# A change to a kernel

A Trainium2 kernel in Tile for eight cores. Each change is traced through the code before it is run; then its result is given, and at the end why.

## The inputs

From the reference program:

~~~python
kernel_name = 'mk_adj_resnorm_d2_adj_r2_8fed75'
_drawn_inputs = setup_float32
def setup_float32(seed: int=0):
    np.random.seed(seed)
    _w = jnp.asarray
    def _rec_inputs():
        import jax
        import jax.numpy as jnp
        _gk = jax.random.key(0)
        x = -0.0005207 + 1.001 * jax.random.normal(jax.random.fold_in(_gk, 1), (8192, 128), jnp.float32)
        _a = jax.random.bernoulli(jax.random.fold_in(_gk, 2), 0.000976562, (8192, 8192))
        _a = jnp.logical_or(_a, jnp.eye(8192, dtype=bool))
        _af = _a.astype(jnp.float32)
        _af = _af * jax.random.uniform(jax.random.fold_in(_gk, 3), (8192, 8192), jnp.float32, 0.05, 1)
        adj = _af
        return (x, adj)
    x, adj = _rec_inputs()
    def _L0_gnn_setup():
        import jax, jax.numpy as jnp
        import numpy as np
        IN_DIM = 128
        OUT_DIM = 128
        N = 8192
        key = jax.random.key(0)
        k_x, k_adj, k_w, k_b = jax.random.split(key, 4)
        x = jax.random.normal(k_x, (N, IN_DIM), dtype=jnp.float32)
        adj = jax.random.uniform(k_adj, (N, N), dtype=jnp.float32)
        bound = 1.0 / np.sqrt(2 * IN_DIM)
        W = jax.random.uniform(k_w, (OUT_DIM, 2 * IN_DIM), dtype=jnp.float32, minval=-bound, maxval=bound)
        b = jax.random.uniform(k_b, (OUT_DIM,), dtype=jnp.float32, minval=-bound, maxval=bound)
        return {'x': x, 'adj': adj, 'W': W, 'b': b}
    _L0_gnn_all = _L0_gnn_setup()
    _L0_gnn_in = {k: v for k, v in _L0_gnn_all.items() if k in ('W', 'b')}
    del _L0_gnn_all
    def _L1_gnn_setup():
        import jax, jax.numpy as jnp
        import numpy as np
        ALPHA = 0.1
        N, F = (8192, 128)
        key = jax.random.key(0)
        k1, k2, k3 = jax.random.split(key, 3)
        x = jax.random.normal(k1, (N, F), dtype=jnp.float32)
        adj = jax.random.uniform(k2, (N, N), dtype=jnp.float32)
        h = jax.random.normal(k3, (N, F), dtype=jnp.float32)
        return {'x': x, 'adj': adj, 'h': h}
    _L1_gnn_all = _L1_gnn_setup()
    _L1_gnn_in = {k: v for k, v in _L1_gnn_all.items() if k in ('h',)}
    del _L1_gnn_all
    return {'x': x, 'adj': adj, 'L0_gnn_W': _L0_gnn_in['W'], 'L0_gnn_b': _L0_gnn_in['b'], 'L1_gnn_h': _L1_gnn_in['h']}
def setup_float32(seed=0):
    import zlib
    import numpy as np
    out = dict(_drawn_inputs(seed))
    spreads = {}
    factors = {}
    for name, (base, spread) in spreads.items():
        noise = np.random.default_rng([zlib.crc32(name.encode()), seed]).standard_normal(out[name].shape)
        drawn = base * np.exp(spread * noise) if base else spread * noise
        out[name] = jnp.asarray(drawn.astype(out[name].dtype))
    for name, factor in factors.items():
        out[name] = (out[name] * factor).astype(out[name].dtype)
    return out
def setup_inputs():
    return {k: jnp.asarray(v).astype(jnp.bfloat16) for k, v in setup_float32(0).items()}
~~~

## The kernel

This version passes the check below.

~~~python
from collections import deque
from contextlib import ExitStack
from concourse import bass, mybir
from concourse.masks import make_identity
FP = mybir.dt.float32
BF = mybir.dt.bfloat16
ALU = mybir.AluOpType
ACT = mybir.ActivationFunctionType
ENG = mybir.EngineType
GROUPS = [list(range(8))]
EPS = 1e-5
NQ = 8
FG = ((0, 1), (2, 3), (4, 5), (6,), (7,))
BANK = ((0, 0), (0, 1), (1, 0), (1, 1), (2, 0), (2, 1), (1, 2), (3, 0))
FGOF = {q: g for g, qs in enumerate(FG) for q in qs}
HN = 4
PREFETCH = 3
MM = 0.066
X1_WAIT, X1_LAST = 6.5, 5.0
def pace():
    t, ts = 4.0, []
    for n in range(4 * NQ):
        ts.append(t)
        t += 3.2 if n < 3 else 1.6
        if n > 8 and n % 4 == 0:
            t += 0.75
    return ts
def input_shard_spec():
    return {
        "adj": (("core_a", "core_b"), None),
        "L1_gnn_h": (("core_a", "core_b"), None),
    }
def kernel(tc, ins, outs):
    nc = tc.nc
    x, adj, W, b, h = (ins[k] for k in ("x", "adj", "L0_gnn_W", "L0_gnn_b", "L1_gnn_h"))
    out = outs[0]
    pid = nc.sync.partition_id()
    blk = pid // 2
    half = pid % 2
    apid = nc.scalar.partition_id()
    with (
        tc.sbuf_pool(name="const", bufs=1) as cpool,
        tc.sbuf_pool(name="wk", bufs=2) as wk,
        tc.psum_pool(name="pacc", bufs=1) as pacc,
        tc.manual_schedule(engines={ENG.PE, ENG.DVE, ENG.Activation, ENG.SP, ENG.Pool}),
    ):
        idb = cpool.tile([128, 128], BF, name="idb")
        make_identity(nc, idb[:])
        ones = cpool.tile([1, 128], BF, name="ones")
        nc.gpsimd.memset(ones[:], 1.0)
        epst = cpool.tile([128, 1], FP, name="epst")
        nc.gpsimd.memset(epst[:], EPS)
        warm = cpool.tile([128, 1], FP, name="warm")
        nc.scalar.activation(warm[:], epst[:], ACT.Sqrt, bias=epst[:])
        wsb = cpool.tile([128, 256], BF, name="wsb")
        bsb = cpool.tile([1, 128], BF, name="bsb")
        xown = cpool.tile([128, 8, 128], BF, name="xown")
        hsb = cpool.tile([128, 8, 128], BF, name="hsb")
        wT = cpool.tile([128, 2, 128], BF, name="wT")
        xT = cpool.tile([128, 8, 128], BF, name="xT")
        adjT = [cpool.tile([128, 32, 128], FP, name=f"adjT{q}") for q in range(NQ)]
        x1all = [cpool.tile([128, 8, 128], BF, name=f"x1all{q}") for q in range(NQ)]
        x1t = cpool.tile([128, 8, 128], FP, name="x1t")
        adjv = adj[:, :].rearrange("(p b k) (a g m) -> b k a g p m", p=128, b=2, a=4, g=4)
        xv = x[:, :].rearrange("(a p k) d -> a p k d", a=4, k=16)
        hv = h[:, :].rearrange("(p b k) d -> b p k d", b=2, k=8)
        def ln_stats(y, n):
            st = wk.tile([128, n, 6], FP, name=f"st{n}")
            mv = wk.tile([128, n, 2], FP, name=f"mv{n}")
            rs = wk.tile([128, n, 1], FP, name=f"rs{n}")
            for k in range(n):
                nc.vector.bn_stats(st[:, k, :], y[:, k, :])
            for k in range(n):
                nc.vector.bn_aggr(mv[:, k, :], st[:, k, :])
            nc.scalar.activation(rs[:], mv[:, :, 1:2], ACT.Sqrt, bias=epst[:])
            return mv, rs
        def ln_norm(y, mv, rs, dst, n):
            nc.vector.reciprocal(rs[:], rs[:])
            for k in range(n):
                nc.vector.tensor_scalar(dst[:, k, :], y[:, k, :], mv[:, k, 0:1], rs[:, k, 0:1],
                                        ALU.subtract, ALU.mult)
        acc = [pacc.tile([128, 4, 128], FP, name=f"acc{i}") for i in range(4)]
        def blockT(q, a, kk):
            return adjT[q][:, a * 8 + kk // 2, :].bitcast(BF).rearrange("p (i e) -> p e i", e=2)[:, kk % 2, :]
        scr = acc[3][:, 3, :]
        todo = sorted(((rc, kc, a) for rc in range(NQ) for kc in range(NQ) for a in range(4)),
                      key=lambda u: (FGOF[u[0]], u[1], u[0], u[2]))
        started, laid, avail = set(), set(), {}
        clk = {"pe": 0.0}
        def l1_mm(rc, kc, a):
            bank, i = BANK[rc]
            for r in (2 * a, 2 * a + 1):
                nc.tensor.matmul(acc[bank][:, i, :], lhsT=blockT(rc, a, 8 * (r % 2) + kc),
                                 rhs=x1all[kc][:, r, :], start=bank not in started,
                                 stop=(kc == NQ - 1 and r == 7), skip_group_check=True)
                started.add(bank)
            clk["pe"] += 2 * MM
        def l1_until(t, most=1000):
            while clk["pe"] < t and most:
                most -= 1
                u = next((u for u in todo if (u[0], u[2]) in laid and clk["pe"] >= avail.get(u[1], 1e9)), None)
                if u is None:
                    nxt = min((v for v in avail.values() if v > clk["pe"]), default=t)
                    clk["pe"] = min(t, nxt)
                else:
                    todo.remove(u)
                    l1_mm(*u)
        st8 = {}
        def send(cc, i, dst, mine):
            inc = cc.remote_dma_broadcast_einops(dst, mine, remote_sem=cc.sems[i], repeat="R p f -> S p R f")
            cc.wait_inc(cc.sems[i], inc, acquire=[dst])
        def epi_a(q):
            y = wk.tile([128, 1, 128], FP, name="y1")
            nc.vector.scalar_tensor_tensor(y[:, 0, :], st8["wp"][:], 0.0, xown[:, q, :], ALU.max, ALU.add)
            st8["ln"] = (y, *ln_stats(y, 1))
        def epi_b(q):
            x1 = wk.tile([128, 1, 128], BF, name="x1")
            ln_norm(*st8["ln"], x1, 1)
            send(st8["cc"], q, x1all[q][:], x1[:, 0, :])
            if q < HN:
                nc.gpsimd.tensor_copy(x1t[:, q, :], x1[:, 0, :])
            else:
                nc.gpsimd.tensor_add(x1t[:, q, :], x1t[:, q, :], x1[:, 0, :])
        with (
            tc.sbuf_pool(name="xp", bufs=1) as xpool,
            tc.sbuf_pool(name="nat", bufs=4) as npool,
            tc.collective(replica_groups=GROUPS, shared_outs=[t[:] for t in x1all], sems=NQ) as cc,
        ):
            st8["cc"] = cc
            nats = deque()
            def load_x(a):
                nc.sync.dma_start(out=xall[:, a].rearrange("p k d -> p (k d)"),
                                  in_=xv[a].rearrange("p k d -> p (k d)"))
            def load(n):
                if n >= 4 * NQ:
                    return
                q, a = n // 4, n % 4
                if 0 < n < 4:
                    load_x(n)
                nt = npool.tile([128, 4, 512], BF, name="nat")
                nc.sync.dma_start(
                    out=nt[:],
                    in_=adjv[bass.ds(half, 1), q, a].rearrange("b g (c v) m -> (b g) c v m", v=4))
                nats.append(nt)
                if n == 0:
                    load_x(0)
                if n == 2:
                    nc.sync.dma_start(out=wsb[:], in_=W[:, :])
                    nc.sync.dma_start(out=bsb[:], in_=b[:].unsqueeze(0))
                if n == 16:
                    nc.sync.dma_start(out=hsb[:].rearrange("p k d -> p (k d)"),
                                      in_=hv[bass.ds(half, 1)].rearrange("b p k d -> p (b k d)"))
            xall = xpool.tile([128, 4, 16, 128], BF, name="xall")
            for n in range(PREFETCH):
                load(n)
            ts = pace()
            def dummy(k):
                for _ in range(k):
                    nc.tensor.matmul(scr, lhsT=idb[:], rhs=idb[:], start=True, stop=True)
            later = {}
            for n in range(4 * NQ):
                q, a = n // 4, n % 4
                if a == 0:
                    hps = pacc.tile([128, 128], FP, name="hps", tag="hps", bufs=2)
                load(n + PREFETCH)
                nt = nats.popleft()
                nc.vector.transpose(
                    adjT[q][:, a * 8:a * 8 + 8, :].rearrange("p s (t v) -> p v s t", v=4),
                    nt[:].bitcast(FP).rearrange("p v (t s) -> p v s t", s=8))
                l1_until(ts[n])
                if n == 3:
                    nc.scalar.copy(xown[:].rearrange("p k d -> p (k d)"),
                                   xall[:].rearrange("p a k d -> p (a k d)")[:, bass.ds(apid * 1024, 1024)])
                    for gg in range(2):
                        px = pacc.tile([128, 4, 128], BF, name="px", tag="misc", bufs=2)
                        for k in range(4):
                            nc.tensor.transpose(px[:, k, :], xown[:, gg * 4 + k, :], idb[:])
                        nc.scalar.copy(xT[:, gg * 4:(gg + 1) * 4, :], px[:])
                if n == 2:
                    pw = pacc.tile([128, 4, 128], BF, name="pw", tag="misc", bufs=2)
                    for k in range(2):
                        nc.tensor.transpose(pw[:, k, :], wsb[:, k * 128:(k + 1) * 128], idb[:])
                    nc.scalar.copy(wT[:], pw[:, 0:2, :])
                if n < 6:
                    dummy(8 if n else 24)
                for kk in range(16):
                    nc.tensor.matmul(hps[:], lhsT=xall[:, a, kk, :], rhs=blockT(q, a, kk),
                                     start=(a == 0 and kk == 0), stop=(a == 3 and kk == 15))
                clk["pe"] = max(clk["pe"], ts[n]) + 16 * MM
                laid.add((q, a))
                if n == 18:
                    h01 = xpool.tile([128, 8, 128], FP, name="h01")
                    nc.gpsimd.tensor_scalar(h01[:], hsb[:], 0.1, None, ALU.mult)
                    nc.gpsimd.tensor_add(x1t[:, 0:HN, :], x1t[:, 0:HN, :], h01[:, 0:HN, :])
                    nc.gpsimd.tensor_copy(x1t[:, HN:, :], h01[:, HN:, :])
                for act in later.pop(n, ()):
                    act()
                if a == 3:
                    hT = wk.tile([128, 128], BF, name="hT")
                    nc.scalar.copy(hT[:], hps[:])
                    wp = pacc.tile([128, 128], FP, name="wp", tag="misc", bufs=2)
                    nc.tensor.matmul(wp[:], lhsT=xT[:, q, :], rhs=wT[:, 0, :], start=True, stop=False)
                    nc.tensor.matmul(wp[:], lhsT=ones[:], rhs=bsb[:], start=False, stop=False)
                    l1_until(clk["pe"] + 0.3)
                    nc.tensor.matmul(wp[:], lhsT=hT[:], rhs=wT[:, 1, :], start=False, stop=True)
                    clk["pe"] += 0.4
                    st8["wp"] = wp
                    avail[q] = clk["pe"] + (X1_WAIT if q < NQ - 1 else X1_LAST)
                    later[n + 1] = [lambda q=q: epi_a(q)]
                    later[n + 2] = [lambda q=q: epi_b(q)]
            for n in sorted(later):
                for act in later[n]:
                    act()
            l1_until(avail[NQ - 1])
        with ExitStack() as ostack, tc.sbuf_pool(name="og", bufs=1) as opool:
            ov = out[:, :].rearrange("(a p b k) d -> b p a (k d)", a=4, b=2, k=8)
            ogs = [opool.tile([128, 8, len(qs), 128], BF, name=f"og{g}") for g, qs in enumerate(FG)]
            cc = ostack.enter_context(tc.collective(replica_groups=GROUPS, shared_outs=[t[:] for t in ogs], sems=len(FG)))
            for g, qs in enumerate(FG):
                n, k0 = len(qs), qs[0]
                for u in [u for u in todo if u[0] in qs]:
                    l1_mm(*u)
                y = wk.tile([128, n, 128], FP, name=f"y{n}")
                nc.vector.scalar_tensor_tensor(y[:], acc[BANK[k0][0]][:, BANK[k0][1]:BANK[k0][1] + n, :], 0.9, x1t[:, k0:k0 + n, :],
                                               ALU.mult, ALU.add)
                mv, rs = ln_stats(y, n)
                o = wk.tile([128, n, 128], BF, name=f"o{n}")
                ln_norm(y, mv, rs, o, n)
                og = ogs[g]
                send(cc, g, og[:].rearrange("p r k d -> p r (k d)"), o[:].rearrange("p k d -> p (k d)"))
                for bb in range(2):
                    nc.sync.dma_start(out=ov[bb, :, :, k0 * 128:(k0 + n) * 128],
                                      in_=og[:].rearrange("p (a b) k d -> b p a (k d)", b=2)[bb])
~~~

## The check

Each version is built for the chip and then run in the instruction-level simulator with its race detector on. The run must end, and the outputs must be finite and agree with the reference within bounds. A version can fail by a data race, a semaphore race, a deadlock, NaN or inf, wrong values, a read of memory that it has not written, or a refusal by the build. The simulator fills memory that was never written with NaN and refuses most reads of bytes that still belong to an earlier tile. Tile gives a tile its slot at its first write; tiles of one tag take their slots in the order in which the code first writes them, while other ready work may be reordered; a deadlock over slots is found when the kernel is built.

## Change 1, to the kernel above

~~~diff
--- before.py
+++ after.py
@@ -16,7 +16,7 @@
 HN = 4
 PREFETCH = 3
 MM = 0.066
-X1_WAIT, X1_LAST = 6.5, 5.0
+X1_WAIT, X1_LAST = 5.8, 3.8
 def pace():
     t, ts = 4.0, []
     for n in range(4 * NQ):
@@ -48,10 +48,8 @@
         make_identity(nc, idb[:])
         ones = cpool.tile([1, 128], BF, name="ones")
         nc.gpsimd.memset(ones[:], 1.0)
-        epst = cpool.tile([128, 1], FP, name="epst")
-        nc.gpsimd.memset(epst[:], EPS)
-        warm = cpool.tile([128, 1], FP, name="warm")
-        nc.scalar.activation(warm[:], epst[:], ACT.Sqrt, bias=epst[:])
+        mhalf = cpool.tile([128, 2], FP, name="mhalf")
+        nc.gpsimd.memset(mhalf[:], -0.5)
         wsb = cpool.tile([128, 256], BF, name="wsb")
         bsb = cpool.tile([1, 128], BF, name="bsb")
         xown = cpool.tile([128, 8, 128], BF, name="xown")
@@ -67,22 +65,22 @@
         def ln_stats(y, n):
             st = wk.tile([128, n, 6], FP, name=f"st{n}")
             mv = wk.tile([128, n, 2], FP, name=f"mv{n}")
-            rs = wk.tile([128, n, 1], FP, name=f"rs{n}")
             for k in range(n):
                 nc.vector.bn_stats(st[:, k, :], y[:, k, :])
             for k in range(n):
                 nc.vector.bn_aggr(mv[:, k, :], st[:, k, :])
-            nc.scalar.activation(rs[:], mv[:, :, 1:2], ACT.Sqrt, bias=epst[:])
-            return mv, rs
-        def ln_norm(y, mv, rs, dst, n):
-            nc.vector.reciprocal(rs[:], rs[:])
+            return mv
+        def ln_norm(y, mv, dst, n):
+            rs = wk.tile([128, n, 1], FP, name=f"rs{n}")
+            nc.gpsimd.tensor_scalar(rs[:], mv[:, :, 1:2], EPS, None, ALU.add)
+            nc.gpsimd.tensor_tensor(rs[:], rs[:], mhalf[:, 0:n].unsqueeze(2), ALU.pow)
             for k in range(n):
-                nc.vector.tensor_scalar(dst[:, k, :], y[:, k, :], mv[:, k, 0:1], rs[:, k, 0:1],
-                                        ALU.subtract, ALU.mult)
+                nc.gpsimd.tensor_scalar(dst[:, k, :], y[:, k, :], mv[:, k, 0:1], rs[:, k, :], ALU.subtract, ALU.mult)
         acc = [pacc.tile([128, 4, 128], FP, name=f"acc{i}") for i in range(4)]
         def blockT(q, a, kk):
             return adjT[q][:, a * 8 + kk // 2, :].bitcast(BF).rearrange("p (i e) -> p e i", e=2)[:, kk % 2, :]
         scr = acc[3][:, 3, :]
+        wps = [pacc.tile([128, 4, 128], FP, name=f"wp{i}") for i in range(2)]
         todo = sorted(((rc, kc, a) for rc in range(NQ) for kc in range(NQ) for a in range(4)),
                       key=lambda u: (FGOF[u[0]], u[1], u[0], u[2]))
         started, laid, avail = set(), set(), {}
@@ -111,8 +109,8 @@
             cc.wait_inc(cc.sems[i], inc, acquire=[dst])
         def epi_a(q):
             y = wk.tile([128, 1, 128], FP, name="y1")
-            nc.vector.scalar_tensor_tensor(y[:, 0, :], st8["wp"][:], 0.0, xown[:, q, :], ALU.max, ALU.add)
-            st8["ln"] = (y, *ln_stats(y, 1))
+            nc.vector.scalar_tensor_tensor(y[:, 0, :], wps[q // 4][:, q % 4, :], 0.0, xown[:, q, :], ALU.max, ALU.add)
+            st8["ln"] = (y, ln_stats(y, 1))
         def epi_b(q):
             x1 = wk.tile([128, 1, 128], BF, name="x1")
             ln_norm(*st8["ln"], x1, 1)
@@ -135,15 +133,13 @@
                 if n >= 4 * NQ:
                     return
                 q, a = n // 4, n % 4
-                if 0 < n < 4:
+                if n < 4:
                     load_x(n)
                 nt = npool.tile([128, 4, 512], BF, name="nat")
                 nc.sync.dma_start(
                     out=nt[:],
                     in_=adjv[bass.ds(half, 1), q, a].rearrange("b g (c v) m -> (b g) c v m", v=4))
                 nats.append(nt)
-                if n == 0:
-                    load_x(0)
                 if n == 2:
                     nc.sync.dma_start(out=wsb[:], in_=W[:, :])
                     nc.sync.dma_start(out=bsb[:], in_=b[:].unsqueeze(0))
@@ -172,17 +168,17 @@
                     nc.scalar.copy(xown[:].rearrange("p k d -> p (k d)"),
                                    xall[:].rearrange("p a k d -> p (a k d)")[:, bass.ds(apid * 1024, 1024)])
                     for gg in range(2):
-                        px = pacc.tile([128, 4, 128], BF, name="px", tag="misc", bufs=2)
+                        px = acc[gg][:].rearrange("p k d -> p (k d)").bitcast(BF).rearrange("p (k d) -> p k d", k=8)
                         for k in range(4):
                             nc.tensor.transpose(px[:, k, :], xown[:, gg * 4 + k, :], idb[:])
-                        nc.scalar.copy(xT[:, gg * 4:(gg + 1) * 4, :], px[:])
+                        nc.scalar.copy(xT[:, gg * 4:(gg + 1) * 4, :], px[:, 0:4, :])
                 if n == 2:
-                    pw = pacc.tile([128, 4, 128], BF, name="pw", tag="misc", bufs=2)
+                    pw = acc[2][:].rearrange("p k d -> p (k d)").bitcast(BF).rearrange("p (k d) -> p k d", k=8)
                     for k in range(2):
                         nc.tensor.transpose(pw[:, k, :], wsb[:, k * 128:(k + 1) * 128], idb[:])
                     nc.scalar.copy(wT[:], pw[:, 0:2, :])
-                if n < 6:
-                    dummy(8 if n else 24)
+                if n < 5:
+                    dummy(14 if n else 60)
                 for kk in range(16):
                     nc.tensor.matmul(hps[:], lhsT=xall[:, a, kk, :], rhs=blockT(q, a, kk),
                                      start=(a == 0 and kk == 0), stop=(a == 3 and kk == 15))
@@ -195,16 +191,22 @@
                     nc.gpsimd.tensor_copy(x1t[:, HN:, :], h01[:, HN:, :])
                 for act in later.pop(n, ()):
                     act()
+                if n in (3, 4):
+                    i = n - 3
+                    for k in range(4):
+                        o = wps[i][:, k, :]
+                        nc.tensor.matmul(o, lhsT=ones[:], rhs=bsb[:], start=k == 0, stop=False, skip_group_check=True)
+                    for k in range(4):
+                        o = wps[i][:, k, :]
+                        nc.tensor.matmul(o, lhsT=xT[:, 4 * i + k, :], rhs=wT[:, 0, :], start=False, stop=False,
+                                         skip_group_check=True)
                 if a == 3:
                     hT = wk.tile([128, 128], BF, name="hT")
                     nc.scalar.copy(hT[:], hps[:])
-                    wp = pacc.tile([128, 128], FP, name="wp", tag="misc", bufs=2)
-                    nc.tensor.matmul(wp[:], lhsT=xT[:, q, :], rhs=wT[:, 0, :], start=True, stop=False)
-                    nc.tensor.matmul(wp[:], lhsT=ones[:], rhs=bsb[:], start=False, stop=False)
                     l1_until(clk["pe"] + 0.3)
-                    nc.tensor.matmul(wp[:], lhsT=hT[:], rhs=wT[:, 1, :], start=False, stop=True)
-                    clk["pe"] += 0.4
-                    st8["wp"] = wp
+                    nc.tensor.matmul(wps[q // 4][:, q % 4, :], lhsT=hT[:], rhs=wT[:, 1, :],
+                                     start=False, stop=True, skip_group_check=True)
+                    clk["pe"] += 0.1
                     avail[q] = clk["pe"] + (X1_WAIT if q < NQ - 1 else X1_LAST)
                     later[n + 1] = [lambda q=q: epi_a(q)]
                     later[n + 2] = [lambda q=q: epi_b(q)]
@@ -223,9 +225,9 @@
                 y = wk.tile([128, n, 128], FP, name=f"y{n}")
                 nc.vector.scalar_tensor_tensor(y[:], acc[BANK[k0][0]][:, BANK[k0][1]:BANK[k0][1] + n, :], 0.9, x1t[:, k0:k0 + n, :],
                                                ALU.mult, ALU.add)
-                mv, rs = ln_stats(y, n)
+                mv = ln_stats(y, n)
                 o = wk.tile([128, n, 128], BF, name=f"o{n}")
-                ln_norm(y, mv, rs, o, n)
+                ln_norm(y, mv, o, n)
                 og = ogs[g]
                 send(cc, g, og[:].rearrange("p r k d -> p r (k d)"), o[:].rearrange("p k d -> p (k d)"))
                 for bb in range(2):
~~~

### Trace

1. Hunks in order.
 - `X1_WAIT, X1_LAST` drop to 5.8 and 3.8, altering only the trace-time model `clk`/`avail`.
 - `epst` and `warm` go; `mhalf` [128,2] FP = -0.5 arrives on Pool.
 - `ln_stats` loses the Sqrt and returns `mv`. `ln_norm` allocates `rs{n}` and does add, pow and normalisation on Pool.
 - Two PSUM tiles `wp0`, `wp1` are added. `epi_a` reads `wps[q // 4][:, q % 4, :]`.
 - `load_x(n)` now comes before each of the first four `nat` loads.
 - `px` and `pw` become bf16 views of `acc[0]`, `acc[1]`, `acc[2]`. Dummy counts change.
 - Bias and x-part matmuls move to n = 3 and 4. The hT matmul accumulates onto them, and `clk` adds 0.1.
 - The tail call sites follow the new signatures.

2. PSUM space. `acc0..3` take 4 banks and `hps` with `bufs=2` takes 2. `wp0` and `wp1` are [128,4,128] fp32 = 2048 bytes, one bank each, so 2. The tag `misc` has no user left: `px`, `pw` and the old `wp` are all rewritten. The total is 8 of 8 banks, which fits exactly.

3. Names. `epst` was read by `warm` and `ln_stats`, both changed. `st8["wp"]` was read only in `epi_a`, also changed. `st8["ln"] = (y, ln_stats(y, 1))` unpacks to `ln_norm(y, mv, x1, 1)`, matching `(y, mv, dst, n)`. The tail calls `ln_norm(y, mv, o, n)`. The loop variable `o` at n = 3, 4 is rebound by `o = wk.tile(...)` before its use in the tail. No stale name remains.

4. Does the transpose view of `acc` have legal form? [128,4,128] fp32 flattens to 512, bitcasts to 1024 bf16 and splits to [128,8,128]. `px[:, k, :]` for k = 0..3 covers bytes 0..1023 in unit-step runs of 256 bytes starting at multiples of 256. The Trainium skill's PSUM page says a 2-byte PE transpose places elements correctly when runs are even and 4-byte aligned; both hold. The copies read `px[:, 0:4, :]` and `pw[:, 0:2, :]`, exactly what was written. No NaN columns are read.

5. Could an L1 accumulation already be live in `acc[0..2]` at n = 2 or 3? `l1_mm` needs `avail`, first set for q = 0 in the `a == 3` block of n = 3, after the transposes. Thus `started` is empty then. The first `l1_mm` in a bank has `start=bank not in started`, true, which clears any bits the dummies left. Its write follows the ScalarE read of the same tile, a write-after-read that Tile orders. Bank 3 holds the dummies at slot 3; they end at n = 4, while rc = 7 is first laid at n = 28. That question is closed by `started`.

6. Written bits in `wps`. At n = 3, i = 0: bias k = 0 with start clears the whole bank over all four quadrants and writes columns 0..127. Bias k = 1, 2, 3 without start find clear bits and overwrite columns 128..511. Then `xT[:, 0..3]` adds. At q = 0 the hT product adds into slot 0; q = 1, 2, 3 do so at n = 7, 11, 15. No other start touches bank wp0. At n = 4, i = 1, `xT[:, 4..7]` fills wp1, used at n = 19, 23, 27, 31. The operands: `wT` written at n = 2, `xT` at n = 3 earlier in the trip, `bsb` loaded in `load(2)`. Bias, x-part and h-part are each added once, so the sum equals the former one.

7. Is the read of slot q safe while later slots are written? `epi_a(0)` is issued at n = 4 and reads wp0 slot 0; the next PE write to wp0 is at n = 7. `epi_a(3)` at n = 16 is the last read of wp0. Same-bank accesses by two engines in one tile are serialised by Tile's bank tracker, so no collision. Every hT matmul precedes its `epi_a` in the trace. At q = 7 the order is n = 31, then `later[32]`, then `later[33]`.

8. Can the shorter waits let `l1_mm(kc=q)` be traced before `epi_b(q)` writes `x1all[q]`? For q = 0, n = 3: ts = 13.6, clk is at least 14.656, then 14.956 and 15.056; avail = 20.86. `epi_b(0)` comes at n = 5, with ts[5] = 16.8. For a middle trip, q = 3, n = 15: clk exceeds ts[15] by about 1.46, so avail is at least ts[15] + 7.2. ts[17] is ts[15] + 1.6 + 1.6 + 0.75 = +3.95, and the one overshoot is at most 0.132. For q = 6, n = 27, `epi_b` at 29 has the same margin. If `clk` runs behind backlog it stays above ts, and `l1_until` then does nothing. For q = 7, avail is set in the last trip and the only further `l1_until` follows both epilogues. The acquire is traced first each time.

9. Do these moves build a cycle between cores? Each PE matmul on `x1all[q]` follows, in queue order, the matmuls that feed that core's own send q. No send waits on later PE work, and all cores run the same order. The tail handles every leftover of `todo` by rc, so no product is dropped.

10. Pool operands. `mv`, `rs`, `mhalf`, `y`, `x1`, `o` are all SBUF, so the ban on PSUM for Pool is respected. Shapes: `mv[:, :, 1:2]` [128,n,1], `mhalf[:, 0:n].unsqueeze(2)` [128,n,1] with n at most 2. The scalars `mv[:, k, 0:1]` and `rs[:, k, :]` are [128,1], both fp32. `mhalf` is memset before use. (var + EPS)^-0.5 equals the former reciprocal of the root. Whether `pow` is accepted in a Pool tensor_tensor, the Trainium skill does not say; this is residual build risk.

11. Pool chain and slots. pow and scale read `rs` in the same partitions that the same core wrote, and Tile tracks the dependencies besides. `rs1`, `mv1`, `y1`, `x1` have two slots; each is consumed at n+2 while the next is written at n+5. In the tail, `rs2` is used by three groups in sequence without any forward wait. `x1t` updates stay in order: slots 0..3 at n = 5, 9, 13, 17, then h01 at 18.

12. Loads. `load_x(3)` is issued in `load(3)` at trip 0, before the xown copy at n = 3. `xall` is created before `load(0)`. All four quarters are loaded once.

13. Forecast: no ordering or value fault was found. The riskiest new access is the partial-start accumulation in `wps`, closed by `start=k == 0` with no other start in that bank. Residual doubt rests on `ALU.pow` on Pool. A pass is expected.

Verdict before the run: it passes the check (chance of passing: 84 in 100).

### Result

The version passed the check.

## Why change 1 passed

A near version was refused by the build:

~~~text
AssertionError: tensor_scalar on nc.gpsimd: op0=subtract and op1=divide must each be one of bypass, add, subtract, mult, max, min, is_equal, is_gt, is_ge, is_le, is_lt, the Pool engine's TENSOR_SCALAR op set (neuron-cc: NCC_IXCG966 "Instruction engine check failed (Pool)"; a bit-vector op pair is a Vector-engine-only form there, NCC_IBIR766). not_equal and the bit-vector ops run on nc.vector.tensor_scalar; divide, pow, mod and abs_max on neither engine's tensor_scalar
~~~

From that version to this one:

~~~diff
--- before.py
+++ after.py
@@ -49,8 +49,6 @@
         ones = cpool.tile([1, 128], BF, name="ones")
         nc.gpsimd.memset(ones[:], 1.0)
-        epst = cpool.tile([128, 1], FP, name="epst")
-        nc.gpsimd.memset(epst[:], EPS)
-        warm = cpool.tile([128, 1], FP, name="warm")
-        nc.scalar.activation(warm[:], epst[:], ACT.Sqrt, bias=epst[:])
+        mhalf = cpool.tile([128, 2], FP, name="mhalf")
+        nc.gpsimd.memset(mhalf[:], -0.5)
         wsb = cpool.tile([128, 256], BF, name="wsb")
         bsb = cpool.tile([1, 128], BF, name="bsb")
@@ -68,15 +66,15 @@
             st = wk.tile([128, n, 6], FP, name=f"st{n}")
             mv = wk.tile([128, n, 2], FP, name=f"mv{n}")
-            sd = wk.tile([128, n, 1], FP, name=f"sd{n}")
             for k in range(n):
                 nc.vector.bn_stats(st[:, k, :], y[:, k, :])
             for k in range(n):
                 nc.vector.bn_aggr(mv[:, k, :], st[:, k, :])
-            nc.scalar.activation(sd[:], mv[:, :, 1:2], ACT.Sqrt, bias=epst[:])
-            return mv, sd
-        def ln_norm(eng, y, mv, sd, dst, n):
+            return mv
+        def ln_norm(y, mv, dst, n):
+            rs = wk.tile([128, n, 1], FP, name=f"rs{n}")
+            nc.gpsimd.tensor_scalar(rs[:], mv[:, :, 1:2], EPS, None, ALU.add)
+            nc.gpsimd.tensor_tensor(rs[:], rs[:], mhalf[:, 0:n].unsqueeze(2), ALU.pow)
             for k in range(n):
-                eng.tensor_scalar(dst[:, k, :], y[:, k, :], mv[:, k, 0:1], sd[:, k, 0:1],
-                                  ALU.subtract, ALU.divide)
+                nc.gpsimd.tensor_scalar(dst[:, k, :], y[:, k, :], mv[:, k, 0:1], rs[:, k, :], ALU.subtract, ALU.mult)
         acc = [pacc.tile([128, 4, 128], FP, name=f"acc{i}") for i in range(4)]
         def blockT(q, a, kk):
@@ -113,8 +111,8 @@
             y = wk.tile([128, 1, 128], FP, name="y1")
             nc.vector.scalar_tensor_tensor(y[:, 0, :], wps[q // 4][:, q % 4, :], 0.0, xown[:, q, :], ALU.max, ALU.add)
-            st8["ln"] = (y, *ln_stats(y, 1))
+            st8["ln"] = (y, ln_stats(y, 1))
         def epi_b(q):
             x1 = wk.tile([128, 1, 128], BF, name="x1")
-            ln_norm(nc.gpsimd, *st8["ln"], x1, 1)
+            ln_norm(*st8["ln"], x1, 1)
             send(st8["cc"], q, x1all[q][:], x1[:, 0, :])
             if q < HN:
@@ -228,7 +226,7 @@
                 nc.vector.scalar_tensor_tensor(y[:], acc[BANK[k0][0]][:, BANK[k0][1]:BANK[k0][1] + n, :], 0.9, x1t[:, k0:k0 + n, :],
                                                ALU.mult, ALU.add)
-                mv, rs = ln_stats(y, n)
+                mv = ln_stats(y, n)
                 o = wk.tile([128, n, 128], BF, name=f"o{n}")
-                ln_norm(nc.vector, y, mv, rs, o, n)
+                ln_norm(y, mv, o, n)
                 og = ogs[g]
                 send(cc, g, og[:].rearrange("p r k d -> p r (k d)"), o[:].rearrange("p k d -> p (k d)"))
~~~

The normalisation moved to Pool, and that is the easiest place to break. The near version passed `nc.gpsimd` into `eng.tensor_scalar(..., ALU.subtract, ALU.divide)`. The build refused it because `divide` is outside the Pool TENSOR_SCALAR op set printed in the message. That rule comes from the message, which adds that neither engine's `tensor_scalar` takes divide or pow. The near version's tail form, `ln_norm(nc.vector, ...)` with the same divide, would therefore be refused too (not run).

This version takes the inverse root before the normalising line. `ALU.add` runs in a Pool `tensor_scalar`, `ALU.pow` in a `tensor_tensor` against `mhalf` = -0.5, and then `ALU.subtract, ALU.mult`, both in the listed set. That gives (var + EPS)^-0.5, the former reciprocal of the Sqrt. The pass shows that the builder takes pow in that form; its behaviour on a chip is not run.

The other risk is the shared bank `wps[i]`. Only `start=k == 0` of the bias matmul clears its written bits. Slots 1 to 3 then overwrite, and the x part and hT part add. The skill's PSUM page states this for groups on disjoint columns of one bank. With no `misc` tile left, the banks are 4 + 2 + 2 = 8.

The trace in hindsight. The forecast was right. Step 10 came closest to the deciding point: it isolated "Whether `pow` is accepted in a Pool tensor_tensor" and left it open, and it did not test subtract, mult and add against an allowed op set. The result settles that doubt for the builder. Step 6 closed the PSUM risk correctly.

Step 11 is partly false: for `rs1` and `x1`, "the next is written at n+5" should be n+6, since both are first written inside `epi_b`; n+5 holds for `mv1` and `y1`. The two slots still suffice. Step 8's numbers recount: 15.056 + 5.8 = 20.856, and 1.6 + 2.35 = 3.95.

To carry over. When a normalisation is moved from Vector to Pool, check each op of each instruction against the op set of that instruction form on that engine, since divide or pow refused in `tensor_scalar` says nothing about pow in `tensor_tensor`.
